# Four-layer graph network: one MLP message layer, three attention layers

A Trainium2 kernel in raw Bass, and a series of changes to it. Each change is traced through the code, then its result is given.

Edges come in chunks of `K` = 13 tiles of 128, double-buffered by `b`. For each chunk SP loads indices, Pool gathers node rows into `G`, DVE builds the 0/1 matrix `memb`, and PE multiplies it with the messages into `ps_sum`, whose `GR` = 7 windows DVE adds into `acc`. Layer 0 forms messages with an MLP, for which PE transposes `memb` and ACT keeps it in `membT`; layers 1 to 3 compute attention scores in `ps_sc`, segment maxima by DVE scans, and a running factor by which `rescale` corrects earlier sums. A node stage between layers turns `acc` into the next table of rows. Engines are ordered only by explicit semaphores, many of them counted once per chunk through `past(l, c)` and `gpast(l, c)`.

## The inputs

The reference program's inputs, by name, type and shape:

~~~text
x: float32 [6250, 128]
src: int32 [206250]
dst: int32 [206250]
edge_attr_64: float32 [206250, 64]
L0_gnn_W1: float32 [320, 128]
L0_gnn_b1: float32 [128]
L0_gnn_W2: float32 [128, 128]
L0_gnn_b2: float32 [128]
L0_gnn_U1: float32 [256, 128]
L0_gnn_c1: float32 [128]
L0_gnn_U2: float32 [128, 128]
L0_gnn_c2: float32 [128]
L0_gnn_gamma: float32 [128]
L0_gnn_beta: float32 [128]
L1_gnn_W: float32 [128, 128]
L1_gnn_att_src: float32 [4, 32]
L1_gnn_att_dst: float32 [4, 32]
L1_gnn_gat_bias: float32 [128]
L1_gnn_skip_W: float32 [128, 128]
L1_gnn_skip_b: float32 [128]
L1_gnn_ln_g: float32 [128]
L1_gnn_ln_b: float32 [128]
L2_gnn_W_src: float32 [128, 128]
L2_gnn_b_src: float32 [128]
L2_gnn_W_dst: float32 [128, 128]
L2_gnn_b_dst: float32 [128]
L2_gnn_W_val: float32 [128, 128]
L2_gnn_b_val: float32 [128]
L2_gnn_attn_l: float32 [4, 32]
L2_gnn_attn_r: float32 [4, 32]
L3_gnn_W: float32 [128, 128]
L3_gnn_att_src: float32 [8, 16]
L3_gnn_att_dst: float32 [8, 16]
L3_gnn_bias: float32 [128]
L3_gnn_gamma: float32 [128]
L3_gnn_beta: float32 [128]
~~~

## The kernel

This version passes the check below. Parts that the changes do not touch are left out, as marked.

~~~python
import concourse.bass as bass
from concourse import mybir
from contextlib import ExitStack
def gnn_program(nc, A, out):
    fp32 = mybir.dt.float32
    i32 = mybir.dt.int32
    ALU = mybir.AluOpType
    ACT = mybir.ActivationFunctionType
    AX = mybir.AxisListType
    P = 128
    N = out.shape[0]
    ED = A["edge_attr_64"].shape[0]
    K = A["src"].shape[2]
    CH = A["src"].shape[0]
    TILES = K * CH
    PAIRS = CH // 2
    GR = -(-K // 2)
    NP = A["x_cols"].shape[1]
    Q = 4
    BLK = Q * P
    NS = NP // BLK
    H, F = 8, 16
    FW = F + 1
    MW = H * FW
    SW = MW + H
    RW = SW + H
    JH = H * K
    S1 = K + 1
    NB = N // 64 + 1
    NBLK = -(-N // P)
    QN = [min(Q, NBLK - Q * s) for s in range(NS)]
    BATCH = [(0, 4), (4, 8), (8, 12), (12, K)]
    HALF = 8
    PARTED = [(0, 6), (6, 11), (11, K)]
    BIG = float(2 ** 100)
    SLOPE = 0.2
    EPS_LN = 1e-5
    PIECES = 4
    PIECE = TILES // PIECES
    JOIN = 2 * H * S1 + 2 * JH
    ctx = ExitStack()
    with ctx:
        def sb(name, shape, dt=fp32):
            return ctx.enter_context(nc.sbuf_tensor(name, shape, dt))
        counters = []
        def sem(name, counter=False):
            s = ctx.enter_context(nc.semaphore(name))
            if counter:
                counters.append(s)
            return s
        def chunk_sem(name):
            return sem(name, counter=True)
        def dram(name, shape, dt=fp32):
            return nc.dram_tensor(name, shape, dt, kind="Internal").ap()
# ... lines 55 to 62 left out
        G = sb("G", [P, 2, K, SW])
# ... lines 64 to 69 left out
        EF = HALF * P
# ... lines 71 to 74 left out
        def part(n):
            o = taken[0]
            taken[0] += n
            return shared[:, o:o + n]
# ... lines 79 to 101 left out
        NH = NBLK * H
# ... lines 103 to 112 left out
        def ring(flat, at, count, width=BLK):
            return flat[:, at:at + count * width].rearrange("p (r n) -> p r n", r=count)
# ... lines 115 to 121 left out
        def rowsof(a):
            return a.rearrange("p (q f) -> p q f", f=P)
# ... lines 124 to 148 left out
        COL = {n: k for k, n in enumerate(
# ... lines 150 to 152 left out
        REP = ["L0_gnn_gamma", "L1_gnn_ln_g", "L0_gnn_c2", "L1_gnn_gat_bias", "L0_gnn_beta", "L1_gnn_ln_b"]
        cols = sb("cols", [P, len(COL)])
        def col(name):
            return cols[:, COL[name]:COL[name] + 1]
        acc_flat = acc[:, :, :].rearrange("p w n -> p (w n)")
        TE = K * P + 1
# ... lines 159 to 161 left out
        TO = 2 * TE + 3 * K * P
        t_dst = acc_flat[:, TO:TO + TILES].bitcast(i32)
        TJ = TO + TILES
        t_join = acc_flat[0:CH, TJ:TJ + JOIN]
        t_small = acc_flat[0:CH, TJ + JOIN:TJ + JOIN + 8 * S1].rearrange("p (m k) -> p m k", m=8)
        TW = TJ + JOIN + 8 * S1
        t_skip = acc_flat[:, TW:TW + P]
        SO = 4 * BLK
        wT = scratch[:, SO:SO + 4 * P].rearrange("p (a n) -> p a n", a=4)
        w2t = scratch[:, SO + 4 * P:SO + 5 * P]
        w1 = scratch[:, SO + 5 * P:SO + 7 * P].rearrange("p (a n) -> p a n", a=2)
        b1rep = scratch[:, SO + 7 * P:SO + 8 * P]
        t_bias = scratch[0:1, SO + 8 * P:SO + 8 * P + 3 * RW].rearrange("p (l n) -> p l n", l=3)
        assert SO + 8 * P + 3 * RW <= 2 * K * SW
        assert TW + P <= (NB + 2) * SW
        ps = ctx.enter_context(nc.psum_tensor("ps", [P, 8, BLK], fp32))
        ps_mT = [ps[:, 0, :], ps[:, 1, :]]
        ps_sum = [ps[:, 2 + g // 3, (g % 3) * SW:(g % 3 + 1) * SW] for g in range(GR)]
        ps_pre = [ps[:, 5, :], ps[:, 6, :]]
        ps_sc = [ps[:, b, 0:P] for b in range(2)]
        ps_fac = ps[:, 6, 3 * P:3 * P + 2 * H]
        ps_run = ps[0:1, 6, 0:2 * H * S1]
        ps_col = ps[:, 6, 2 * P:2 * P + 2]
        ps_wgt = ps[:, 7, 0:JH]
        ps_max = ps[:, 7, P:P + JH]
        ps_iota = ps[:, 7, 3 * P:4 * P]
        n_aggT, n_hidden, n_update, n_turned = (ps[:, k, :] for k in range(4))
        n_tab = [ps[:, 4 + k, 0:2 * RW] for k in range(2)]
        n_some = ps[0:NBLK, 4, 0:P]
        n_weighed, n_y_rows, f_relu_rows = ps[:, 0:2, :], ps[:, 6:8, :], ps[:, 4:6, :]
        loaded = sem("inputs_loaded")
        first_loaded = sem("first_inputs_loaded")
        x_loaded = [sem(f"features_loaded{k}") for k in range(4)]
        row0_stored = [sem(f"first_rows_stored{k}") for k in range(4)]
        gather_paced = sem("gather_paced")
        built = sem("constants_built")
# ... lines 198 to 205 left out
        acc_clear = sem("accumulators_cleared")
        iota_kept = sem("counts_kept")
        adz_clear = sem("padded_scores_cleared")
        gathered = [[sem(f"rows_gathered{m}_{b}") for b in range(2)] for m in range(2)]
        idx_loaded = [sem(f"indices_loaded{b}") for b in range(2)]
        ef_loaded = [sem(f"edge_features_loaded{b}") for b in range(2)]
        marks_loaded = [sem(f"marks_loaded{b}") for b in range(2)]
        memb_ready = chunk_sem("membership_ready")
        turned = [chunk_sem(f"membership_turned{j}") for j in range(4)]
        turned_kept = [chunk_sem(f"membership_turned_kept{j}") for j in range(4)]
        spread_in = [sem(f"targets_spread{b}") for b in range(2)]
        spread_ready = chunk_sem("spread_membership_ready")
        messages = chunk_sem("messages_ready")
        summed = [chunk_sem(f"window_sums_of_part{p}_ready") for p in range(3)]
        added = [chunk_sem(f"window_sums_added{g}") for g in range(GR)]
        pre_ready = [chunk_sem(f"preactivation_ready{j}") for j in range(4)]
        pre_added = [chunk_sem(f"preactivation_added{j}") for j in range(4)]
        hidden = [chunk_sem(f"hidden_ready{j}") for j in range(4)]
        sc_kept = chunk_sem("source_scores_kept")
        sc_ready = chunk_sem("scores_ready")
        sc_copied = chunk_sem("scores_copied")
        adz_ready = chunk_sem("target_scores_padded")
        dst_done = chunk_sem("target_scores_added")
# ... lines 229 to 258 left out
        CHUNK_ROWS = [slice(0, CH // 16 * 16), slice(CH // 16 * 16, CH)]
        N_LOADS = 16 + len(COL) + len(REP)
        N_BUILT = 11
        XP = [0, 1, 4, 8, NS]
        STEP_TABLES, STEP_ATT = 16, 17
        INNER, OUTER = 2 * NS, 3 * NS
        SLOTS = range(-3, NS + 4)
        PART = 4
        def at(t, late):
            return t - late if 0 <= t - late < NS else None
        def cols_of(s):
            return slice(s * BLK, s * BLK + QN[s] * P)
        def even(s, a, b):
            return acc[:, 8 * s + 1:8 * s + 2 * QN[s]:2, a:b]
        def odd_low(s, a, b):
            return acc[0:64, 8 * s:8 * s + 2 * QN[s] - 1:2, a:b]
        def odd_high(s, a, b):
            return acc[64:P, 8 * s + 2:8 * s + 2 * QN[s] + 1:2, a:b]
        PARTS = [(0, PART * Q), (PART * Q, NBLK)]
        def shares(m, s):
            return sel[:, m, s * Q * H:(s * Q + QN[s]) * H].rearrange("p (q h) -> p q h", h=H)
        def ring_uses(g, count):
            return g // count
        def past(l, c):
            return 2 + CH * l + c
        def gpast(l, c):
            return 2 + CH * (l - 1) + c
        @block.sync
        def _(sp):
            n_in = [0]
            def load(dst, src, s=loaded):
                sp.dma_start(dst, src).then_inc(s, 16)
                n_in[0] += s is loaded
# ... lines 292 to 298 left out
            def load_indices(l, c, b):
                sp.dma_start(idx[:, b, :], A["src"][bass.ds(c, 1), :, :]
                             .rearrange("o p k -> p (o k)")).then_inc(idx_loaded[b], 16)
            def load_edge_features(c, b):
                t0 = c * (K * P)
                sp.dma_start(ef[0:ED, b, :], A["edge_attr_64"][:, bass.ds(t0, EF)]).then_inc(ef_loaded[b], 16)
                sp.dma_start(ef[ED:2 * ED, b, 0:K * P - EF],
                             A["edge_attr_64"][:, bass.ds(t0 + EF, K * P - EF)]).then_inc(ef_loaded[b], 16)
# ... lines 307 to 310 left out
            def store_first(s):
                sp.wait_ge(row0_ready, s + 1)
                sp.dma_start(rows[0][s * BLK:(s + 1) * BLK, :].rearrange("(q p) c -> p q c", p=P),
                             rowsof(scratch[:, (s % 4) * BLK:(s % 4 + 1) * BLK])).then_inc(row0_stored[s % 4], 16)
# ... lines 315 to 347 left out
            def spread_targets(l, c, b):
                sp.dma_start(spread[b].rearrange("p k n -> p (k n)"),
                             rel_all[bass.ds(c, 1), :].to_broadcast([P, K * P])).then_inc(spread_in[b], 16)
            def load_marks(l, c, b):
                sp.dma_start(marks[0:JH, b, :], marks_all[bass.ds(c * K, K), :].unsqueeze(0)
                             .to_broadcast([H, K, 3 * P])).then_inc(marks_loaded[b], 16)
                sp.dma_start(join[0:1, b, :], joins_all[bass.ds(c, 1), :]).then_inc(marks_loaded[b], 16)
            def edges(l, c, b, h, last=False):
                if last:
                    return
                sp.wait_ge(gathered[l // 2][b], 16 * K * (PAIRS * (l % 2) + h + 1))
                load_indices(l, c + 2, b)
                if l == 0:
                    sp.wait_ge(pre_ready[3], past(0, c))
                    load_edge_features(c + 2, b)
                else:
                    sp.wait_ge(dst_done, gpast(l, c))
                    spread_targets(l, c + 2, b)
                    sp.wait_ge(max_ready, gpast(l, c))
                    sp.wait_ge(maxf_ready, gpast(l, c))
                    sp.wait_ge(carry_ready, gpast(l, c))
                    load_marks(l, c + 2, b)
# ... lines 370 to 384 left out
            def store_features(l, s):
                g = NS * l + s
                n, r = QN[s], g % 3
                sp.wait_ge(n_xnew, g + 1)
                sp.dma_start(xrows[l + 1][s * BLK:s * BLK + n * P, :].rearrange("(q p) c -> p q c", p=P),
                             rowsof(s_new[:, r, 0:n * P])).then_inc(xnew_stored[r], 16)
            def store_table(l, s):
                g = NS * l + s
                n, r = QN[s], g % 2
                sp.wait_ge(n_tab_in, g + 1)
                sp.dma_start(rows[l + 1][s * BLK:s * BLK + n * P, :].rearrange("(q p) c -> p q c", p=P),
                             tab[:, r, 0:n, 0:SW]).then_inc(stored[r], 16)
            def node_stage(l):
                sp.wait_ge(summed[2], past(l, CH - 1))
                if l == 0:
                    sp.wait_ge(tables_in, 16 * 10)
# ... lines 401 to 449 left out
        def _(pool):
# ... lines 451 to 477 left out
            def edges(l, c, b, h, early=False):
                pool.wait_ge(idx_loaded[b], 16 * (PAIRS * l + h + 1))
                if not early:
                    pool.wait_ge(messages, past(l, c - 2))
                pool.sem_inc(gather_paced, 1)
                for t in range(K):
                    nc.gpsimd.indirect_dma_start(
                        G[:, b, t, 0:rows[l].shape[1]], None, rows[l],
                        bass.IndirectOffsetOnAxis(idx[:, b, t:t + 1], 0)).then_inc(gathered[l // 2][b], 16)
            def base_rows(l, s):
# ... lines 488 to 492 left out
                if l == 0:
                    nc.gpsimd.tensor_tensor(rowsof(s_base[:, g % 2, 0:n * P]), rowsof(s_x[:, x, 0:n * P]),
                                            reps[:, 2, :].unsqueeze(1).to_broadcast([P, n, P]), ALU.add).then_inc(n_base, 1)
                else:
                    pool.wait_ge(own_in[x], 16 * (len([k for k in range(NS, g) if k % 3 == x]) + 1))
                    pool.wait_ge(n_sel, 1 if s < PART else 2)
                    nc.gpsimd.tensor_tensor(
                        s_base[:, g % 2, 0:n * P].rearrange("p (q h f) -> p q h f", q=n, h=H),
                        own_rows[:, x, 0:n, :].rearrange("p q (h f) -> p q h f", h=H)[:, :, :, 0:F],
                        shares(0, s).unsqueeze(3).to_broadcast([P, n, H, F]), ALU.mult).then_inc(n_base, 1)
            def residual_rows(l, s):
                g = NS * l + s
# ... lines 505 to 509 left out
                nc.gpsimd.tensor_tensor(rowsof(s_xb[:, x, 0:n * P]), rowsof(s_x[:, x, 0:n * P]),
                                        reps[:, 4 + l, :].unsqueeze(1).to_broadcast([P, n, P]), ALU.add).then_inc(n_xb, 1)
            def power(k, l, s):
                g = NS * l + s
# ... lines 514 to 533 left out
            for l in range(4):
                if l:
                    pool.wait_ge(summed[2], past(l - 1, CH - 1))
                    node_stage(l - 1)
                    for r in range(2):
# ... lines 539 to 559 left out
        def _(pe):
# ... lines 561 to 592 left out
            def turn(l, c, b, batches):
                if 0 in batches:
                    pe.wait_ge(memb_ready, past(l, c))
                for j in batches:
                    if j < 2:
# ... lines 598 to 605 left out
            def sums(l, c, b, width, parts):
                if c is not None:
                    pe.wait_ge(added[GR - 1], past(l, c - 1))
                for k in range(K):
                    if l == 0 and k in (0, 4, 8, 12):
# ... lines 611 to 613 left out
                    for p in range(3):
                        if k + 1 == PARTED[p][1]:
                            last.then_inc(summed[p], 1)
            def window_numbers(c):
                return nc.values_load_multi_w_load_instructions(
                    jtab[0:1, bass.ds(c * GR, GR)], engines=(pe.engine,), min_val=0, max_val=NB - 1,
                    skip_runtime_bounds_check_because="targets are node numbers")[1]
            def pre(c, b, j, win):
                pe.wait_ge(turned_kept[j], past(0, c))
                if j < 2:
# ... lines 624 to 626 left out
                for k in range(*BATCH[j]):
                    o = ps_pre[j % 2][:, (k - BATCH[j][0]) * P:(k - BATCH[j][0] + 1) * P]
                    mm(o, membT[:, k, :], btab[:, bass.ds(win[k // 2], 1), :].rearrange("p o f -> p (o f)"),
                       start=True, stop=False)
                    h = k // HALF
                    last = mm(o, ef[:, b, (k - h * HALF) * P:(k - h * HALF + 1) * P], w1e[:, h, :], start=False, stop=True)
                last.then_inc(pre_ready[j], 1)
            def mlp(c, b, h, ahead=True):
                win = window_numbers(c)
                pe.wait_ge(ef_loaded[b], 32 * (h + 1))
                pre(c, b, 0, win)
                pre(c, b, 1, win)
                if ahead:
                    turn(0, c + 1, 1 - b, (0, 1))
                pre(c, b, 2, win)
                if ahead:
                    turn(0, c + 1, 1 - b, (2,))
                pre(c, b, 3, win)
                if ahead:
                    turn(0, c + 1, 1 - b, (3,))
                sums(0, c, b, P + 1, None)
            def target_scores(l, c, b, k0, k1):
                if k0 == 0:
                    pe.wait_ge(adz_ready, gpast(l, c))
                    pe.wait_ge(spread_ready, gpast(l, c))
                    pe.wait_ge(sc_copied, gpast(l, c - 2))
                for k in range(k0, k1):
                    last = mm(ps_sc[b][0:JH, :], adz[:, k // 2, K - 1 - k:K - 1 - k + JH], spread[b][:, k, :],
                              start=k == 0, stop=False)
                if k1 == K:
                    last.then_inc(dst_done, 1)
            def attention(l, c, b, ahead=True):
                pe.wait_ge(sc_kept, gpast(l, c))
                mm(ps_sc[b][0:JH, :], sflat[:, :], ident[:, :], start=False, stop=True).then_inc(sc_ready, 1)
                if ahead:
                    target_scores(l, c + 1, 1 - b, 0, 5)
                pe.wait_ge(seg_all, gpast(l, c))
                for w, e, s in ((0, P - 1, 1), (1, 0, 0)):
                    last = mm(ps_run[:, w * H * S1:(w + 1) * H * S1].rearrange("p (h k) -> p h k", h=H)[:, :, s:s + K],
                              segm[0:JH, e:e + 1], ident[0:JH, 0:JH].rearrange("p (h k) -> p h k", h=H),
                              start=True, stop=True)
                last.then_inc(ends_out, 1)
                if ahead:
                    target_scores(l, c + 1, 1 - b, 5, 9)
                pe.wait_ge(run_kept, gpast(l, c))
                pe.wait_ge(carry_ready, gpast(l, c))
                for w in range(2):
                    last = mm(ps_col[0:JH, w:w + 1], carry[0:1, w * JH:(w + 1) * JH], ones[0:1, 0:1],
                              start=True, stop=True)
                last.then_inc(carry_out, 1)
                if ahead:
                    target_scores(l, c + 1, 1 - b, 9, K)
                if l == 1:
                    pe.wait_ge(maxf_ready, gpast(l, c))
                    nc.tensor.transpose(ps_max, maxf[0:JH, :], ident[0:JH, 0:JH]).then_inc(maxf_turned, 1)
                pe.wait_ge(wgt_ready, gpast(l, c))
                nc.tensor.transpose(ps_wgt, wgt[0:JH, :], ident[0:JH, 0:JH]).then_inc(wgt_turned, 1)
                pe.wait_ge(memb_ready, past(l, c))
                pe.wait_ge(fac_less, gpast(l, c))
                mm(ps_fac, memb[0:1, b, 0:P], factor[0:1, 2 * H:4 * H], start=True, stop=True).then_inc(fac_out, 1)
                pe.wait_ge(messages, past(l, c))
                if l == 1:
                    pe.wait_ge(maxf_kept, gpast(l, c))
                sums(l, c, b, SW if l == 1 else MW, None)
            def edges(l, c, b, h, ahead=True):
                if l == 0:
                    mlp(c, b, h, ahead)
                else:
                    attention(l, c, b, ahead)
            def turn_means(s):
                pe.wait_ge(n_agg, s + 1)
# ... lines 698 to 767 left out
            for l in range(4):
                if l:
                    pe.wait_ge(added[GR - 1], past(l - 1, CH - 1))
                    node_stage(l - 1)
                    pe.wait_ge(n_tab_in, NS * l)
# ... lines 773 to 801 left out
        def _(act):
            def copy(dst, src):
                return nc.scalar.activation(dst, src, ACT.Copy)
# ... lines 805 to 808 left out
            for k in range(NBLK // 4 + 1):
# ... lines 810 to 816 left out
                copy(btab[0:64, 2 * (j + first) - 1:2 * (j + m) - 2:2, :], src[0:64, first:m, :]).then_inc(btab_ready, 1)
            def keep_turned(l, c, j):
                act.wait_ge(turned[j], past(l, c))
                if l == 0:
                    act.wait_ge(pre_ready[j], past(l, c - 1))
                k0, k1 = BATCH[j]
                copy(membT[:, k0:k1, :], ps_mT[j % 2][:, 0:(k1 - k0) * P].rearrange("p (k n) -> p k n", k=k1 - k0)
                     ).then_inc(turned_kept[j], 1)
            def window_numbers(c):
                return nc.values_load_multi_w_load_instructions(
                    jtab[0:1, bass.ds(c * GR, GR)], engines=(act.engine,), min_val=0, max_val=NB - 1,
                    skip_runtime_bounds_check_because="targets are node numbers")[1]
            def pad_scores(l, c):
                win = window_numbers(c)
                act.wait_ge(dst_done, gpast(l, c - 1))
                for g in range(GR):
                    last = copy(adz[:, g, K - 1:K - 1 + JH].rearrange("p (h k) -> p h k", k=K)[:, :, 0],
                                adt[:, bass.ds(win[g] + 1, 1), :].rearrange("p o h -> p (o h)"))
                last.then_inc(adz_ready, 1)
            def relu(c, b, j):
                act.wait_ge(pre_added[j], past(0, c))
                m = msg[:, b, BATCH[j][0]:BATCH[j][1], 0:P]
                nc.scalar.activation(m, m, ACT.Relu).then_inc(hidden[j], 1)
            def mlp(c, b, ahead=True):
                for j in range(4):
                    relu(c, b, j)
                    if ahead and j == 1:
                        keep_turned(0, c + 1, 0)
                        keep_turned(0, c + 1, 1)
                    if ahead and j > 1:
                        keep_turned(0, c + 1, j)
            def attention(l, c, b, h, ahead=True):
                act.wait_ge(gathered[l // 2][b], 16 * K * (PAIRS * (l % 2) + h + 1))
                copy(sflat[:, :].rearrange("p (h k) -> p h k", h=H),
                     G[:, b, :, MW:SW].rearrange("p k h -> p h k")).then_inc(sc_kept, 1)
                if ahead:
                    pad_scores(l, c + 1)
                act.wait_ge(seg_fwd, gpast(l, c))
                copy(pair_sm[0:JH, 0:P], ps_sc[b][0:JH, :]).then_inc(sc_copied, 1)
                act.wait_ge(fac_diff, gpast(l, c))
                nc.scalar.activation(factor[0:1, 2 * H:3 * H], factor[0:1, 2 * H:3 * H], ACT.Exp).then_inc(fac_exp, 1)
                if l == 1:
                    act.wait_ge(maxf_turned, gpast(l, c))
                    copy(msg[:, b, :, MW:SW].rearrange("p k h -> p h k"),
                         ps_max.rearrange("p (h k) -> p h k", h=H)).then_inc(maxf_kept, 1)
                act.wait_ge(diff_ready, gpast(l, c))
                nc.scalar.activation(wgt[0:JH, :], diff[0:JH, :], ACT.Exp).then_inc(wgt_ready, 1)
            def edges(l, c, b, h, ahead=True):
                if l == 0:
                    mlp(c, b, ahead)
                else:
                    attention(l, c, b, h, ahead)
            def normalise(dst, src, k, r, n, signal):
                for q in range(n):
                    f = slice(q * P, (q + 1) * P)
                    last = nc.scalar.activation(dst[:, f], src[:, f], ACT.Identity, bias=shift[:, k, r, q:q + 1],
                                                scale=rstd[:, k, r, q:q + 1])
                last.then_inc(signal, 1)
            def keep_means(s):
                act.wait_ge(n_aggT_out, s + 1)
                if s >= 2:
                    act.wait_ge(n_hid_out, s - 1)
                n = QN[s] * P
                copy(s_agg[:, s % 2, 0:n], n_aggT[:, 0:n]).then_inc(n_aggT_in, 1)
# ... lines 881 to 887 left out
            def inner(l, s):
                g = NS * l + s
                act.wait_ge(n_shift[0], g + 1)
                if s >= 2:
                    act.wait_ge(n_var[1], g - 1)
                normalise(n_y_rows[:, g % 2, :], s_r[:, g % 2, :], 0, g % 2, QN[s], n_y)
# ... lines 894 to 901 left out
            def keep_rows(l, s):
                g = NS * l + s
                act.wait_ge(n_newT, g + 1)
                copy(xT[:, cols_of(s)], n_turned[:, 0:QN[s] * P]).then_inc(n_kept, 1)
# ... lines 906 to 915 left out
            def own_weights(part):
                j0, j1 = PARTS[part]
                act.wait_ge(n_dm, part + 1)
                e = sel[:, :, j0 * H:j1 * H]
                nc.scalar.activation(e, e, ACT.Exp).then_inc(n_w, 1)
# ... lines 921 to 947 left out
            for l in range(4):
                if l:
                    act.wait_ge(added[GR - 1], past(l - 1, CH - 1))
                    node_stage(l - 1)
                    act.wait_ge(n_adt, NS * l)
                    act.wait_ge(adz_clear, l)
                if l:
                    pad_scores(l, 0)
                for j in range(4):
                    if l == 0:
                        keep_turned(0, 0, j)
                edges(l, 0, 0, 0)
                with act.Fori(0, PAIRS - 1) as i:
                    edges(l, 2 * i + 1, 1, i)
                    edges(l, 2 * i + 2, 0, i + 1)
                edges(l, CH - 1, 1, PAIRS - 1, ahead=False)
            for s in range(NS):
                act.wait_ge(n_newT, OUTER + s + 1)
                n = QN[s] * P
                nc.scalar.activation(acc_flat[:, s * BLK:s * BLK + n], n_turned[:, 0:n], ACT.Identity,
                                     bias=col("L3_gnn_bias")).then_inc(b_in, 1)
            act.wait_ge(bn_ready, 1)
            def batch_normalise(s):
                if s >= 2:
                    act.wait_ge(f_res, s - 1)
                n = QN[s] * P
                nc.scalar.activation(f_relu_rows[:, s % 2, 0:n], acc_flat[:, s * BLK:s * BLK + n], ACT.Relu, bias=bnsc[:, 1:2],
                                     scale=bnsc[:, 0:1]).then_inc(f_relu, 1)
            def last_rows(s):
                g = INNER + s
                act.wait_ge(n_shift[0], g + 1)
                if s >= 3:
                    act.wait_ge(xnew_stored[g % 3], 16 * ring_uses(g, 3))
                normalise(s_new[:, g % 3, :], ps[:, s % 2, :], 0, s % 2, QN[s], n_xnew)
# ... lines 982 to 989 left out
        def _(dve):
            tt, ts, stt = nc.vector.tensor_tensor, nc.vector.tensor_scalar, nc.vector.scalar_tensor_tensor
            scan = nc.vector.tensor_tensor_scan
            done = [0]
            def link(ins):
                done[0] += 1
                ins.then_inc(step, 1)
                dve.wait_ge(step, done[0])
# ... lines 998 to 1000 left out
            def first_rows(s):
                dve.wait_ge(row0_out, s + 1)
                if s >= 4:
                    dve.wait_ge(row0_stored[s % 4], 16 * (s // 4))
                tt(rowsof(scratch[:, (s % 4) * BLK:(s % 4 + 1) * BLK]), rowsof(ps[:, s % 2, :]),
                   b1rep.unsqueeze(1).to_broadcast([P, Q, P]), ALU.add).then_inc(row0_ready, 1)
            dve.wait_ge(first_loaded, 16 * 3)
            for s in range(NS):
# ... lines 1009 to 1013 left out
            link(nc.vector.tensor_copy(rel[:, :], t_dst))
            def make_membership(l, c, b):
                for p in range(3):
                    k0, k1 = PARTED[p]
                    n = k1 - k0
                    r = rel[:, bass.ds(c * K + k0, n)].unsqueeze(2).to_broadcast([P, n, P])
                    w = ps_iota.unsqueeze(1).to_broadcast([P, n, P])
                    dve.wait_ge(summed[p], past(l, c - 2))
                    last = tt(memb[:, b, k0 * P:k1 * P].rearrange("p (k n) -> p k n", k=n), r, w, ALU.is_equal)
                last.then_inc(memb_ready, 1)
            def late_setup():
                dve.wait_ge(built, N_BUILT)
# ... lines 1026 to 1062 left out
            def extend_weights():
# ... lines 1064 to 1069 left out
                nc.vector.tensor_copy(biasrep[:, :, :].rearrange("p l n -> p (l n)"), ps[:, 7, 0:3 * RW]).then_inc(setup_copied, 1)
            def window_numbers(c):
                return nc.values_load_multi_w_load_instructions(
                    jtab[0:1, bass.ds(c * GR, GR)], engines=(dve.engine,), min_val=0, max_val=NB - 1,
                    skip_runtime_bounds_check_because="targets are node numbers")[1]
            def keep_factor(l, c):
                dve.wait_ge(fac_out, gpast(l, c))
                ts(fspread[:, :], ps_fac, 1.0, None, ALU.add).then_inc(fac_spread, 1)
            def rescale(l, c, win):
                dve.wait_ge(fac_spread, gpast(l, c))
                two = acc[:, bass.ds(win[0], 2), :]
                dve.wait_ge(added[GR - 1], past(l, c - 1))
                if l == 1:
                    tt(two[:, :, MW:SW], two[:, :, MW:SW], fspread[:, H:2 * H].unsqueeze(1).to_broadcast([P, 2, H]), ALU.mult)
                a = two[:, :, 0:MW].rearrange("p w (h c) -> p w h c", h=H)
                tt(a, a, fspread[:, 0:H].unsqueeze(1).unsqueeze(3).to_broadcast([P, 2, H, FW]), ALU.mult).then_inc(fac_used, 1)
            def add_sums(l, c, win, g0, g1):
                width = (P + 1, SW, MW, MW)[l]
                for g in range(g0, g1):
                    if g == 0 and l:
                        dve.wait_ge(fac_used, gpast(l, c))
                    else:
                        dve.wait_ge(added[g - 1], past(l, c) if g else past(l, c - 1))
                    a = acc[:, bass.ds(win[g] + 1, 1), 0:width].rearrange("p o n -> p (o n)")
                    tt(a, a, ps_sum[g][:, 0:width], ALU.add).then_inc(added[g], 1)
            def mlp(c, b, h, prev=True, ahead=True):
                if ahead:
                    make_membership(0, c + 1, 1 - b)
                if prev:
                    win = window_numbers(c - 1)
                    dve.wait_ge(summed[2], past(0, c - 1))
                    add_sums(0, c - 1, win, 0, GR)
                dve.wait_ge(gathered[0][b], 16 * K * (h + 1))
                for j in range(4):
                    k0, k1 = BATCH[j]
                    dve.wait_ge(pre_ready[j], past(0, c))
                    o = tt(msg[:, b, k0:k1, 0:P], G[:, b, k0:k1, 0:P],
                           ps_pre[j % 2][:, 0:(k1 - k0) * P].rearrange("p (k f) -> p k f", k=k1 - k0),
                           ALU.add)
                    o.then_inc(pre_added[j], 1)
                dve.wait_ge(pre_added[3], past(0, c))
                dve.sem_inc(messages, 1)
            def hk(a):
                return a.rearrange("p (h k) -> p h k", h=H)
            def spread_membership(l, b, h):
                dve.wait_ge(spread_in[b], 16 * (PAIRS * (l - 1) + h + 1))
                ts(spread[b][:, :, :], spread[b][:, :, :], number[:, 0:1], None, ALU.is_equal).then_inc(spread_ready, 1)
            def attention(l, c, b, h, prev=True, ahead=True):
                if prev:
                    win = window_numbers(c - 1)
                if ahead:
                    spread_membership(l, 1 - b, h + b)
                make_membership(l, c, b)
                if prev:
                    keep_factor(l, c - 1)
                    rescale(l, c - 1, win)
                    dve.wait_ge(summed[0], past(l, c - 1))
                    add_sums(l, c - 1, win, 0, 3)
                brk, nf, nl = (marks[0:JH, b, m * P:(m + 1) * P] for m in range(3))
                sm = segm[0:JH, :]
                dve.wait_ge(marks_loaded[b], 32 * (PAIRS * (l - 1) + h + 1))
                dve.wait_ge(sc_ready, gpast(l, c))
                scan(sm, brk, ps_sc[b][0:JH, :], -BIG, ALU.add, ALU.max).then_inc(seg_fwd, 1)
                dve.wait_ge(seg_fwd, gpast(l, c))
                body = segm[0:JH, 0:P - 1][:, ::-1]
                scan(body, marks[0:JH, b, 1:P][:, ::-1], body, segm[0:JH, P - 1:P], ALU.add, ALU.max).then_inc(seg_all, 1)
                if prev:
                    dve.wait_ge(summed[1], past(l, c - 1))
                    add_sums(l, c - 1, win, 3, 4)
                HS = H * S1
                fwd, bwd = runs[0:1, 0:HS], runs[0:1, HS:2 * HS]
                dve.wait_ge(ends_out, gpast(l, c))
                dve.wait_ge(seg_all, gpast(l, c))
                scan(fwd, join[0:1, b, 0:HS], ps_run[:, 0:HS], -BIG, ALU.add, ALU.max).then_inc(run_fwd, 1)
                scan(bwd[:, ::-1], join[0:1, b, HS:2 * HS][:, ::-1], ps_run[:, HS:2 * HS][:, ::-1], -BIG,
                     ALU.add, ALU.max).then_inc(run_back, 1)
                dve.wait_ge(run_fwd, gpast(l, c))
                dve.wait_ge(run_back, gpast(l, c))
# ... lines 1148 to 1152 left out
                dve.wait_ge(carry_ready, gpast(l, c))
                if prev:
                    dve.wait_ge(fac_spread, gpast(l, c - 1))
                c0 = hk(carry[0:1, 0:JH])[:, :, 0]
                nc.vector.tensor_copy(factor[0:1, 0:H], c0).then_inc(fac_max, 1)
                tt(factor[0:1, H:2 * H], c0, hk(bwd)[:, :, 0], ALU.max).then_inc(fac_raw, 1)
                dve.wait_ge(fac_max, gpast(l, c))
                dve.wait_ge(fac_raw, gpast(l, c))
                f2 = factor[0:1, 0:2 * H]
                stt(f2, f2, SLOPE, f2, ALU.mult, ALU.max).then_inc(fac_soft, 1)
                dve.wait_ge(fac_soft, gpast(l, c))
                tt(factor[0:1, 2 * H:3 * H], factor[0:1, 0:H], factor[0:1, H:2 * H], ALU.subtract).then_inc(fac_diff, 1)
                top = pair_sm[0:JH, P:2 * P]
                dve.wait_ge(carry_out, gpast(l, c))
                stt(top, nf, ps_col[0:JH, 0:1], sm, ALU.add, ALU.max).then_inc(max_first, 1)
                dve.wait_ge(max_first, gpast(l, c))
                stt(top, nl, ps_col[0:JH, 1:2], top, ALU.add, ALU.max).then_inc(max_ready, 1)
                dve.wait_ge(max_ready, gpast(l, c))
                if l == 1:
                    stt(maxf[0:JH, :], brk, -1.0 / BIG, top, ALU.mult, ALU.mult).then_inc(maxf_ready, 1)
                    dve.wait_ge(maxf_ready, gpast(l, c))
                else:
                    dve.sem_inc(maxf_ready, 1)
                dve.wait_ge(sc_copied, gpast(l, c))
                both = pair_sm[0:JH, :]
                stt(both, both, SLOPE, both, ALU.mult, ALU.max).then_inc(softened, 1)
                dve.wait_ge(softened, gpast(l, c))
                tt(diff[0:JH, :], pair_sm[0:JH, 0:P], top, ALU.subtract).then_inc(diff_ready, 1)
                dve.wait_ge(fac_exp, gpast(l, c))
                ts(factor[0:1, 2 * H:3 * H], factor[0:1, 2 * H:3 * H], 1.0, None, ALU.subtract).then_inc(fac_less, 1)
                if prev:
                    dve.wait_ge(summed[2], past(l, c - 1))
                    add_sums(l, c - 1, win, 4, GR)
                dve.wait_ge(wgt_turned, gpast(l, c))
                tt(msg[:, b, :, 0:MW].rearrange("p k (h f) -> p k h f", h=H),
                   G[:, b, :, 0:MW].rearrange("p k (h f) -> p k h f", h=H),
                   ps_wgt.rearrange("p (h k) -> p k h", h=H).unsqueeze(3).to_broadcast([P, K, H, FW]),
                   ALU.mult).then_inc(messages, 1)
            def edges(l, c, b, h, prev=True, ahead=True):
                if l == 0:
                    mlp(c, b, h, prev, ahead)
                else:
                    attention(l, c, b, h, prev, ahead)
            def finish_edges(l):
                win = window_numbers(CH - 1)
                if l:
                    keep_factor(l, CH - 1)
                    rescale(l, CH - 1, win)
                dve.wait_ge(summed[0], past(l, CH - 1))
                add_sums(l, CH - 1, win, 0, 3)
                dve.wait_ge(summed[2], past(l, CH - 1))
                add_sums(l, CH - 1, win, 3, GR)
                dve.wait_ge(added[GR - 1], past(l, CH - 1))
            count = [0]
            def then(ins):
                count[0] += 1
                ins.then_inc(nvec, 1)
                dve.wait_ge(nvec, count[0])
            def moments(src, k, r, n, signal):
# ... lines 1212 to 1216 left out
                then(o)
                ts(varn[:, k, r, 0:n], mv[:, k, r, 0:n, 1], EPS_LN, None, ALU.add).then_inc(signal, 1)
            def shifts(k, r, n, ready, value, signal):
                dve.wait_ge(ready, value)
                stt(shift[:, k, r, 0:n], mv[:, k, r, 0:n, 0], -1.0, rstd[:, k, r, 0:n], ALU.mult,
                    ALU.mult).then_inc(signal, 1)
            def of_heads(a, n=F):
                return a.rearrange("p q (h f) -> p q h f", h=H)[:, :, :, 0:n]
            def all_sums(dst, a, j0, j1, step=1):
                def cols_at(p0, p1, i):
                    v = acc[p0:p1, 2 * j0 + i:2 * j1 + i - 1:2, :]
                    return v[:, :, a] if step == 1 else v[:, :, 0:MW].rearrange("p j (h f) -> p j h f", h=H)[:, :, :, a]
                tt(dst[0:64], cols_at(0, 64, 1), cols_at(0, 64, 0), ALU.add)
                then(tt(dst[64:P], cols_at(64, P, 1), cols_at(64, P, 2), ALU.add))
            def both_halves(s, a, b):
                e = even(s, a, b)
                tt(e[0:64], e[0:64], odd_low(s, a, b), ALU.add)
                then(tt(e[64:P], e[64:P], odd_high(s, a, b), ALU.add))
                return e
            def by_head(a):
                return a.rearrange("p (j h) -> p j h", h=H)
            def counts_of_all():
# ... lines 1239 to 1242 left out
                then(nc.vector.reciprocal(inverse, inverse))
                tt(some, number, inverse, ALU.mult).then_inc(n_counts, 1)
            def own_scores(part):
                j0, j1 = PARTS[part]
# ... lines 1247 to 1256 left out
                then(stt(all3, all3, SLOPE, all3, ALU.mult, ALU.max))
                tt(sel[:, :, d], em[:, 0:2, d], em[:, 2:3, d].to_broadcast([P, 2, n]), ALU.subtract).then_inc(n_dm, 1)
            def own_shares(part):
                j0, j1 = PARTS[part]
# ... lines 1261 to 1279 left out
            def weighed(e, w, dst=None):
                n = w.shape[1]
                f = of_heads(e)
                return tt(f if dst is None else dst, f, w.unsqueeze(3).to_broadcast([P, n, H, F]), ALU.mult)
            def wide(a, n):
                return a.rearrange("p (q h f) -> p q h f", q=n, h=H)
            def weights_of(s):
                return zsum[:, s * Q * H:(s * Q + QN[s]) * H].rearrange("p (q h) -> p q h", h=H)
            def means(s):
                e = both_halves(s, 0, P)
                inv = counts[:, 1, s * Q:s * Q + QN[s]].unsqueeze(2).to_broadcast([P, QN[s], P])
                tt(e, e, inv, ALU.mult).then_inc(n_agg, 1)
            def shared_sums(s):
                g = NS + s
                weighed(both_halves(s, 0, MW), shares(1, s), wide(n_weighed[:, g % 2, 0:QN[s] * P], QN[s])).then_inc(n_agg, 1)
# ... lines 1295 to 1325 left out
            def value_sums(s):
                g = NS * 2 + s
                weighed(both_halves(s, 0, MW), weights_of(s), wide(n_weighed[:, g % 2, 0:QN[s] * P], QN[s])).then_inc(n_agg, 1)
# ... lines 1329 to 1386 left out
            for l in range(4):
# ... lines 1388 to 1398 left out
                    extend_weights()
                    for k in range(4):
                        dve.wait_ge(row0_stored[k], 16 * len(range(k, NS, 4)))
                    link(nc.vector.memset(msg[:, :, :, P:P + 1], 1.0))
                    dve.wait_ge(built, N_BUILT)
                    dve.wait_ge(btab_ready, NBLK // 4 + 1)
                else:
                    dve.wait_ge(n_adt, NS * l)
                nc.vector.tensor_copy(ps_iota, iota[:, :]).then_inc(iota_kept, 1)
                dve.wait_ge(iota_kept, l + 1)
                if l:
                    spread_membership(l, 0, 0)
                if l == 0:
                    make_membership(0, 0, 0)
                    edges(l, 0, 0, 0, prev=False)
                    dve.wait_ge(tables_in, 16 * 10)
                nc.vector.memset(acc[:, :, :], 0.0).then_inc(acc_clear, 1)
                dve.wait_ge(acc_clear, l + 1)
                if l:
                    edges(l, 0, 0, 0, prev=False)
                with dve.Fori(0, PAIRS - 1) as i:
                    edges(l, 2 * i + 1, 1, i)
                    edges(l, 2 * i + 2, 0, i + 1)
                edges(l, CH - 1, 1, PAIRS - 1, ahead=False)
                finish_edges(l)
            inverse_weights(1e-16, 1e-30, 0)
# ... lines 1425 to 1438 left out
            then(nc.vector.bn_aggr(bnmv[:, :], bnst[:, :, :].rearrange("p k s -> p (k s)")))
            ts(bnsc[:, 0:1], bnmv[:, 1:2], EPS_LN, None, ALU.add).then_inc(bn_var, 1)
            dve.wait_ge(bn_rstd, 1)
            then(tt(bnsc[:, 0:1], bnsc[:, 0:1], col("L3_gnn_gamma"), ALU.mult))
# ... lines 1443 to 1460 left out
def _lay(a, pad, value):
    import numpy as np
    return np.pad(a, [(0, pad)] + [(0, 0)] * (a.ndim - 1), constant_values=value)
def kernel(**inputs):
# ... lines 1465 to 1467 left out
    P, K = 128, 13
# ... lines 1469 to 1495 left out
    for name, v in arrays.items():
        aps[name] = nc.dram_tensor(f"in_{name}", v.shape, mybir.dt.from_np(v.dtype), kind="ExternalInput").ap()
        fed[f"in_{name}"] = v
    out = nc.dram_tensor("out", (n, P), mybir.dt.float32, kind="ExternalOutput").ap()
# ... lines 1500 to 1503 left out
~~~

## The check

Each version is built for the chip and then run in the instruction-level simulator with its race detector on. The run must end, and the outputs must be finite and agree with the reference within bounds. A version can fail by a data race (a PSUM bank conflict among them), a semaphore race, a deadlock, NaN or inf, wrong values, a read of memory that it has not written, or a refusal by the build. The simulator fills memory that was never written with NaN and refuses most reads of bytes that still belong to an earlier tile.

## Change 1, to the kernel above

~~~diff
--- before.py
+++ after.py
@@ -1134,8 +1134,9 @@
                 body = segm[0:JH, 0:P - 1][:, ::-1]
                 scan(body, marks[0:JH, b, 1:P][:, ::-1], body, segm[0:JH, P - 1:P], ALU.add, ALU.max).then_inc(seg_all, 1)
                 if prev:
-                    dve.wait_ge(summed[1], past(l, c - 1))
-                    add_sums(l, c - 1, win, 3, 4)
+                    dve.wait_ge(summed[2], past(l, c - 1))
+                    rescale(l, c - 1, win)
+                    add_sums(l, c - 1, win, 0, 3)
                 HS = H * S1
                 fwd, bwd = runs[0:1, 0:HS], runs[0:1, HS:2 * HS]
                 dve.wait_ge(ends_out, gpast(l, c))
@@ -1162,6 +1163,8 @@
                 stt(f2, f2, SLOPE, f2, ALU.mult, ALU.max).then_inc(fac_soft, 1)
                 dve.wait_ge(fac_soft, gpast(l, c))
                 tt(factor[0:1, 2 * H:3 * H], factor[0:1, 0:H], factor[0:1, H:2 * H], ALU.subtract).then_inc(fac_diff, 1)
+                if prev:
+                    add_sums(l, c - 1, win, 3, 5)
                 top = pair_sm[0:JH, P:2 * P]
                 dve.wait_ge(carry_out, gpast(l, c))
                 stt(top, nf, ps_col[0:JH, 0:1], sm, ALU.add, ALU.max).then_inc(max_first, 1)
~~~

In DVE's `attention`, the change replaces the mid-chunk `add_sums` of window 3 with a wait on `summed[2]`, a `rescale` and an `add_sums` of windows 0 to 2, and inserts one of windows 3 and 4 after `fac_diff`. Two things are to be checked: whether each window of `acc` is rescaled and added exactly once per chunk, and whether `fac_used` and `added` match the counts their waits expect.

With `K` = 13, `GR` is 7. The top of `attention` still holds `rescale(l, c - 1, win)` and `add_sums(l, c - 1, win, 0, 3)`. The replaced block calls both again, the insertion adds windows 3 and 4, and the untouched `add_sums(l, c - 1, win, 4, GR)` adds 4 to 6. For every chunk but the last, which `finish_edges` adds, the factor is applied twice and windows 0, 1, 2 and 4 are added twice. Those wrong sums show only when the outputs are compared.

`fac_used` rises once per `rescale`. At chunk 1 of layer 1 the first `rescale` already brings it to `gpast(1, 0)`, the value that `add_sums` waits for at `g == 0`. The second `rescale` then writes windows `win[0]` and `win[0] + 1` of `acc` with two `tt` instructions. The `add_sums` behind it finds its wait already met and reads window `win[0] + 1`, with nothing holding it until those writes finish.

The Trainium skill's page "VectorE: DVE Perf Modes" says that a read after write on this engine needs a semaphore. This read of `acc` races during the run, before any comparison.

Verdict: it fails with a data race.

Result: the version failed with a data race.

~~~text
RaceCondition: Single-core race (core 0)
READ(acc) without proper synchronization with prior op WRITE(acc) which is DVE instruction #2187, but this READ is only synchronized with DVE instructions through #2185.
Prior Instruction I-7768 : DVE TensorTensor wait:S[window_sums_added6]>=R[DVE_tmp_7673] out=[dt.float32@acc_set:R[DVE_tmp_7714][[14400, 128], [144, 2], [1, 8]]] in=[dt.float32@acc_set:R[DVE_tmp_7714][[14400, 128], [144, 2], [1, 8]], dt.float32@shared_set+3718:[[14592, 128], [0, 2], [1, 8]]] op=AluOpType.mult 
Current Instruction I-7771 : DVE TensorTensor wait:S[factor_applied]>=R[DVE_tmp_7701] out=[dt.float32@acc_set:R[DVE_tmp_7732][[14400, 128], [1, 144]]] in=[dt.float32@acc_set:R[DVE_tmp_7732][[14400, 128], [1, 144]], dt.float32@ps_set+1024:[[4096, 128], [1, 144]]] op=AluOpType.add  update:S[window_sums_added0]++1
~~~

## Change 2, to the kernel above

~~~diff
--- before.py
+++ after.py
@@ -185,6 +185,7 @@
         ps_wgt = ps[:, 7, 0:JH]
         ps_max = ps[:, 7, P:P + JH]
         ps_iota = ps[:, 7, 3 * P:4 * P]
+        ps_number = ps[:, 7, 2 * P:2 * P + 1]
         n_aggT, n_hidden, n_update, n_turned = (ps[:, k, :] for k in range(4))
         n_tab = [ps[:, 4 + k, 0:2 * RW] for k in range(2)]
         n_some = ps[0:NBLK, 4, 0:P]
@@ -1113,7 +1114,8 @@
                 return a.rearrange("p (h k) -> p h k", h=H)
             def spread_membership(l, b, h):
                 dve.wait_ge(spread_in[b], 16 * (PAIRS * (l - 1) + h + 1))
-                ts(spread[b][:, :, :], spread[b][:, :, :], number[:, 0:1], None, ALU.is_equal).then_inc(spread_ready, 1)
+                tt(spread[b][:, :, :], spread[b][:, :, :], ps_number.unsqueeze(2).to_broadcast([P, K, P]),
+                   ALU.is_equal).then_inc(spread_ready, 1)
             def attention(l, c, b, h, prev=True, ahead=True):
                 if prev:
                     win = window_numbers(c - 1)
@@ -1405,7 +1407,8 @@
                 else:
                     dve.wait_ge(n_adt, NS * l)
                 nc.vector.tensor_copy(ps_iota, iota[:, :]).then_inc(iota_kept, 1)
-                dve.wait_ge(iota_kept, l + 1)
+                nc.vector.tensor_copy(ps_number, number[:, 0:1]).then_inc(iota_kept, 1)
+                dve.wait_ge(iota_kept, 2 * (l + 1))
                 if l:
                     spread_membership(l, 0, 0)
                 if l == 0:
~~~

The change copies `number` into a PSUM column, `ps_number`, each layer, and `spread_membership` compares against that column broadcast through `tt` instead of a per-partition scalar. Two things are to be checked: whether `ps_number` keeps its value in bank 7, free of colliding accesses, through every `spread_membership` of a layer, and whether every wait on `iota_kept` matches its two increments per layer.

`ps_number` is column 256 of bank 7. In the attention layers PE's transposes write columns 0 to 103 (`ps_wgt`) and 128 to 231 (`ps_max`), and `ps_iota` holds 384 to 511, so the value stays. `n_y_rows` covers the bank in the node stage, but the copy is repeated every layer. At the top of chunk c, `spread_membership` follows DVE's `wgt_turned` wait of chunk c - 1. That transpose came after `wgt_ready`, which ACT raises after its `ps_max` copy. Chunk c's transposes wait for `maxf_ready` and `wgt_ready`, and both depend on DVE instructions behind the new read. Bank 7 is therefore free of PE and ACT during it. At chunk 0 the reads stand behind the `ps_iota` copy, which wrote bank 7 at that point of the layer before the change too, and ahead of the layer's transposes.

Each layer now issues two copies that each add 1 to `iota_kept`, giving 2 * (l + 1) in layer l. `dve.wait_ge(iota_kept, 2 * (l + 1))` asks for that total and stands before `spread_membership(l, 0, 0)` and `make_membership(0, 0, 0)`, so both copies are finished first. The `tt` takes one PSUM input beside `spread[b]` and compares the same per-partition number.

Verdict: it passes the check.

Result: the version passed the check.

## Change 3, to the kernel above

~~~diff
--- before.py
+++ after.py
@@ -178,7 +178,7 @@
         ps_mT = [ps[:, 0, :], ps[:, 1, :]]
         ps_sum = [ps[:, 2 + g // 3, (g % 3) * SW:(g % 3 + 1) * SW] for g in range(GR)]
         ps_pre = [ps[:, 5, :], ps[:, 6, :]]
-        ps_sc = [ps[:, b, 0:P] for b in range(2)]
+        ps_sc = [ps[:, 5, b * P:(b + 1) * P] for b in range(2)]
         ps_fac = ps[:, 6, 3 * P:3 * P + 2 * H]
         ps_run = ps[0:1, 6, 0:2 * H * S1]
         ps_col = ps[:, 6, 2 * P:2 * P + 2]
@@ -649,7 +649,6 @@
                 if k0 == 0:
                     pe.wait_ge(adz_ready, gpast(l, c))
                     pe.wait_ge(spread_ready, gpast(l, c))
-                    pe.wait_ge(sc_copied, gpast(l, c - 2))
                 for k in range(k0, k1):
                     last = mm(ps_sc[b][0:JH, :], adz[:, k // 2, K - 1 - k:K - 1 - k + JH], spread[b][:, k, :],
                               start=k == 0, stop=False)
@@ -658,16 +657,12 @@
             def attention(l, c, b, ahead=True):
                 pe.wait_ge(sc_kept, gpast(l, c))
                 mm(ps_sc[b][0:JH, :], sflat[:, :], ident[:, :], start=False, stop=True).then_inc(sc_ready, 1)
-                if ahead:
-                    target_scores(l, c + 1, 1 - b, 0, 5)
                 pe.wait_ge(seg_all, gpast(l, c))
                 for w, e, s in ((0, P - 1, 1), (1, 0, 0)):
                     last = mm(ps_run[:, w * H * S1:(w + 1) * H * S1].rearrange("p (h k) -> p h k", h=H)[:, :, s:s + K],
                               segm[0:JH, e:e + 1], ident[0:JH, 0:JH].rearrange("p (h k) -> p h k", h=H),
                               start=True, stop=True)
                 last.then_inc(ends_out, 1)
-                if ahead:
-                    target_scores(l, c + 1, 1 - b, 5, 9)
                 pe.wait_ge(run_kept, gpast(l, c))
                 pe.wait_ge(carry_ready, gpast(l, c))
                 for w in range(2):
@@ -675,13 +670,15 @@
                               start=True, stop=True)
                 last.then_inc(carry_out, 1)
                 if ahead:
-                    target_scores(l, c + 1, 1 - b, 9, K)
+                    pe.wait_ge(sc_copied, gpast(l, c))
+                    target_scores(l, c + 1, 1 - b, 0, 8)
                 if l == 1:
                     pe.wait_ge(maxf_ready, gpast(l, c))
                     nc.tensor.transpose(ps_max, maxf[0:JH, :], ident[0:JH, 0:JH]).then_inc(maxf_turned, 1)
                 pe.wait_ge(wgt_ready, gpast(l, c))
                 nc.tensor.transpose(ps_wgt, wgt[0:JH, :], ident[0:JH, 0:JH]).then_inc(wgt_turned, 1)
-                pe.wait_ge(memb_ready, past(l, c))
+                if ahead:
+                    target_scores(l, c + 1, 1 - b, 8, K)
                 pe.wait_ge(fac_less, gpast(l, c))
                 mm(ps_fac, memb[0:1, b, 0:P], factor[0:1, 2 * H:4 * H], start=True, stop=True).then_inc(fac_out, 1)
                 pe.wait_ge(messages, past(l, c))
@@ -1115,27 +1112,24 @@
                 dve.wait_ge(spread_in[b], 16 * (PAIRS * (l - 1) + h + 1))
                 ts(spread[b][:, :, :], spread[b][:, :, :], number[:, 0:1], None, ALU.is_equal).then_inc(spread_ready, 1)
             def attention(l, c, b, h, prev=True, ahead=True):
-                if prev:
-                    win = window_numbers(c - 1)
                 if ahead:
                     spread_membership(l, 1 - b, h + b)
-                make_membership(l, c, b)
-                if prev:
-                    keep_factor(l, c - 1)
-                    rescale(l, c - 1, win)
-                    dve.wait_ge(summed[0], past(l, c - 1))
-                    add_sums(l, c - 1, win, 0, 3)
+                    make_membership(l, c + 1, 1 - b)
                 brk, nf, nl = (marks[0:JH, b, m * P:(m + 1) * P] for m in range(3))
                 sm = segm[0:JH, :]
                 dve.wait_ge(marks_loaded[b], 32 * (PAIRS * (l - 1) + h + 1))
                 dve.wait_ge(sc_ready, gpast(l, c))
                 scan(sm, brk, ps_sc[b][0:JH, :], -BIG, ALU.add, ALU.max).then_inc(seg_fwd, 1)
+                if prev:
+                    win = window_numbers(c - 1)
+                    keep_factor(l, c - 1)
                 dve.wait_ge(seg_fwd, gpast(l, c))
                 body = segm[0:JH, 0:P - 1][:, ::-1]
                 scan(body, marks[0:JH, b, 1:P][:, ::-1], body, segm[0:JH, P - 1:P], ALU.add, ALU.max).then_inc(seg_all, 1)
                 if prev:
-                    dve.wait_ge(summed[1], past(l, c - 1))
-                    add_sums(l, c - 1, win, 3, 4)
+                    dve.wait_ge(summed[2], past(l, c - 1))
+                    rescale(l, c - 1, win)
+                    add_sums(l, c - 1, win, 0, 3)
                 HS = H * S1
                 fwd, bwd = runs[0:1, 0:HS], runs[0:1, HS:2 * HS]
                 dve.wait_ge(ends_out, gpast(l, c))
@@ -1162,6 +1156,8 @@
                 stt(f2, f2, SLOPE, f2, ALU.mult, ALU.max).then_inc(fac_soft, 1)
                 dve.wait_ge(fac_soft, gpast(l, c))
                 tt(factor[0:1, 2 * H:3 * H], factor[0:1, 0:H], factor[0:1, H:2 * H], ALU.subtract).then_inc(fac_diff, 1)
+                if prev:
+                    add_sums(l, c - 1, win, 3, 5)
                 top = pair_sm[0:JH, P:2 * P]
                 dve.wait_ge(carry_out, gpast(l, c))
                 stt(top, nf, ps_col[0:JH, 0:1], sm, ALU.add, ALU.max).then_inc(max_first, 1)
@@ -1181,8 +1177,7 @@
                 dve.wait_ge(fac_exp, gpast(l, c))
                 ts(factor[0:1, 2 * H:3 * H], factor[0:1, 2 * H:3 * H], 1.0, None, ALU.subtract).then_inc(fac_less, 1)
                 if prev:
-                    dve.wait_ge(summed[2], past(l, c - 1))
-                    add_sums(l, c - 1, win, 4, GR)
+                    add_sums(l, c - 1, win, 5, GR)
                 dve.wait_ge(wgt_turned, gpast(l, c))
                 tt(msg[:, b, :, 0:MW].rearrange("p k (h f) -> p k h f", h=H),
                    G[:, b, :, 0:MW].rearrange("p k (h f) -> p k h f", h=H),
@@ -1408,8 +1403,8 @@
                 dve.wait_ge(iota_kept, l + 1)
                 if l:
                     spread_membership(l, 0, 0)
+                make_membership(l, 0, 0)
                 if l == 0:
-                    make_membership(0, 0, 0)
                     edges(l, 0, 0, 0, prev=False)
                     dve.wait_ge(tables_in, 16 * 10)
                 nc.vector.memset(acc[:, :, :], 0.0).then_inc(acc_clear, 1)
~~~

The change moves `ps_sc` into bank 5, runs `target_scores` later and in two pieces, builds `memb` one chunk ahead and delays DVE's `rescale` and `add_sums`. Two things are to be checked: whether PE's reads of `memb` stay ordered after `make_membership` without the `memb_ready` wait, and whether both readers of `ps_sc[b]` have finished before `target_scores` writes bank 5.

In layers after the first, `make_membership` for chunk c runs in DVE's `attention` for chunk c - 1, or before `edges(l, 0, 0, 0, prev=False)` when c is 0. DVE raises `fac_less` for chunk c later. PE's first read of that `memb` buffer, the `ps_fac` matmul, stands behind `pe.wait_ge(fac_less, gpast(l, c))`, and `sums` follows it. The Trainium skill's page "PSUM — Partial Sum Buffer" gives DVE a strict FIFO queue with increments on completion, so the buffer is complete. Its overwrite waits for `summed[p]` of two chunks earlier.

DVE's `scan` of `ps_sc[b]` raises `seg_fwd`; ACT's `copy` waits for that and raises `sc_copied`. `pe.wait_ge(sc_copied, gpast(l, c))` stands directly before `target_scores(l, c + 1, 1 - b, 0, 8)`, so one count covers both readers. Tiles 8 to 12 follow on PE. The transposes between write bank 7, and `ps_fac` and `sums`, issued before the closing matmul, write banks 6 and 2 to 4, so the open group in bank 5 keeps its bits, and the next scan waits for `sc_ready`.

`add_sums` covers windows 0 to 2, 3 to 4 and 5 to 6 once each, after one `rescale`.

Verdict: it passes the check.

Result: the version passed the check.
